# Rebalancing the kernel's tail: the last shared sub-block's low-part split, its projection order, the final additions and the last output stores

A Trainium2 kernel in raw Bass, reviewed for correctness before it was run.

## The reference

~~~python
import numpy as np
import jax
import jax.numpy as jnp
def _softmax(x, axis=-1):
    return jax.nn.softmax(x, axis=axis)
def _gelu(x):
    return jax.nn.gelu(x, approximate=True)
def _silu(x):
    return jax.nn.silu(x)
def _sigmoid(x):
    return jax.nn.sigmoid(x)
def _layernorm(x, axis=-1, eps=1e-05):
    m = jnp.mean(x, axis=axis, keepdims=True)
    v = jnp.var(x, axis=axis, keepdims=True)
    return (x - m) / jnp.sqrt(v + eps)
def _scatter_add(tgt, idx, src, axis=0):
    return tgt.at[idx].add(src)
def _segment_sum(src, seg, n):
    return jax.ops.segment_sum(src, seg, n)
kernel_name = 'mk_flamingo_gated_d1_seqx_r4_4e4fe0'
def setup_inputs(seed: int=0):
    np.random.seed(seed)
    _w = jnp.asarray
    def _rec_inputs():
        import jax
        import jax.numpy as jnp
        _rk = jax.random.key(seed)
        x = 7.22e-05 + 1 * jax.random.normal(jax.random.fold_in(_rk, 1), (2, 1024, 256), jnp.float32)
        _lenS = 1024 - jax.random.randint(jax.random.fold_in(_rk, 7), (2,), 0, max(1, 1024 // 4) + 1, jnp.int32)
        _lenS2 = 64 - jax.random.randint(jax.random.fold_in(_rk, 8), (2,), 0, max(1, 64 // 4) + 1, jnp.int32)
        _ctx_768P = jax.random.normal(jax.random.fold_in(_rk, 11), (2, 16, 192), jnp.float32)
        _ctx_768c = jax.random.dirichlet(jax.random.fold_in(_rk, 511), 0.3 * jnp.ones((16,), jnp.float32), (2, 64))
        _ctx_768t = jnp.einsum('bsk,bkd->bsd', _ctx_768c, _ctx_768P)
        _ctx_768t = _ctx_768t * jax.lax.rsqrt(jnp.mean(jnp.square(_ctx_768t)) + 1e-12) * 0.953939
        ctx_768 = -0.000191848 + 0.999787 * (_ctx_768t + 0.3 * jax.random.normal(jax.random.fold_in(_rk, 611), (2, 64, 192), jnp.float32))
        _g = jax.random.normal(jax.random.fold_in(_rk, 9001), (2, 1), jnp.float32)
        _g = jnp.sign(_g) * jnp.maximum(jnp.abs(_g), 1.0) + (_g == 0) * 1.0
        g_xattn = _g[0]
        g_ffn = _g[1]
        return (x, ctx_768, g_xattn, g_ffn)
    x, ctx_768, g_xattn, g_ffn = _rec_inputs()
    def _L0_xattn_setup():
        import jax, jax.numpy as jnp
        import numpy as np
        DIM = 256
        CTX_DIM = 192
        H = 16
        DH = 64
        INNER = H * DH
        EPS = 1e-05
        def layer_norm(x, gamma, beta):
            mu = jnp.mean(x, axis=-1, keepdims=True)
            var = jnp.mean(jnp.square(x - mu), axis=-1, keepdims=True)
            return (x - mu) * jax.lax.rsqrt(var + EPS) * gamma + beta
        key = jax.random.key(seed)
        ks = jax.random.split(key, 8)
        B, N, M = (4, 512, 512)
        x = jax.random.normal(ks[0], (B, N, DIM), dtype=jnp.float32)
        context = jax.random.normal(ks[1], (B, M, CTX_DIM), dtype=jnp.float32)
        g_x = jnp.ones((DIM,), jnp.float32)
        b_x = jnp.zeros((DIM,), jnp.float32)
        g_c = jnp.ones((CTX_DIM,), jnp.float32)
        b_c = jnp.zeros((CTX_DIM,), jnp.float32)
        Wq = jax.random.normal(ks[2], (DIM, INNER), dtype=jnp.float32) / np.sqrt(DIM)
        Wk = jax.random.normal(ks[3], (CTX_DIM, INNER), dtype=jnp.float32) / np.sqrt(CTX_DIM)
        Wv = jax.random.normal(ks[4], (CTX_DIM, INNER), dtype=jnp.float32) / np.sqrt(CTX_DIM)
        Wo = jax.random.normal(ks[5], (INNER, DIM), dtype=jnp.float32) / np.sqrt(INNER)
        return {'x': x, 'context': context, 'g_x': g_x, 'b_x': b_x, 'g_c': g_c, 'b_c': b_c, 'Wq': Wq, 'Wk': Wk, 'Wv': Wv, 'Wo': Wo}
    _L0_xattn_all = _L0_xattn_setup()
    _L0_xattn_in = {k: v for k, v in _L0_xattn_all.items() if k in ('g_x', 'b_x', 'g_c', 'b_c', 'Wq', 'Wk', 'Wv', 'Wo')}
    del _L0_xattn_all
    def _L0_ffn_setup():
        import jax, jax.numpy as jnp
        import numpy as np
        TOP_K = 2
        def gelu(x):
            return jax.nn.gelu(x, approximate=False)
        key = jax.random.key(seed)
        ks = jax.random.split(key, 6)
        B, L, D, H, E, S = (4, 512, 256, 512, 8, 2)
        sd = 0.02
        return {'x': jax.random.normal(ks[0], (B, L, D), dtype=jnp.float32), 'router_w': jax.random.normal(ks[1], (D, E), dtype=jnp.float32) * sd, 'router_b': jnp.zeros((E,), dtype=jnp.float32), 'w1': jax.random.normal(ks[2], (E, D, H), dtype=jnp.float32) * sd, 'b1': jnp.zeros((E, H), dtype=jnp.float32), 'w2': jax.random.normal(ks[3], (E, H, D), dtype=jnp.float32) * sd, 'b2': jnp.zeros((E, D), dtype=jnp.float32), 'sw1': jax.random.normal(ks[4], (S, D, H), dtype=jnp.float32) * sd, 'sb1': jnp.zeros((S, H), dtype=jnp.float32), 'sw2': jax.random.normal(ks[5], (S, H, D), dtype=jnp.float32) * sd, 'sb2': jnp.zeros((S, D), dtype=jnp.float32)}
    _L0_ffn_all = _L0_ffn_setup()
    _L0_ffn_in = {k: v for k, v in _L0_ffn_all.items() if k in ('router_w', 'router_b', 'w1', 'b1', 'w2', 'b2', 'sw1', 'sb1', 'sw2', 'sb2')}
    del _L0_ffn_all
    return {'x': x, 'ctx_768': ctx_768, 'g_xattn': g_xattn, 'g_ffn': g_ffn, 'L0_xattn_g_x': _L0_xattn_in['g_x'], 'L0_xattn_b_x': _L0_xattn_in['b_x'], 'L0_xattn_g_c': _L0_xattn_in['g_c'], 'L0_xattn_b_c': _L0_xattn_in['b_c'], 'L0_xattn_Wq': _L0_xattn_in['Wq'], 'L0_xattn_Wk': _L0_xattn_in['Wk'], 'L0_xattn_Wv': _L0_xattn_in['Wv'], 'L0_xattn_Wo': _L0_xattn_in['Wo'], 'L0_ffn_router_w': _L0_ffn_in['router_w'], 'L0_ffn_router_b': _L0_ffn_in['router_b'], 'L0_ffn_w1': _L0_ffn_in['w1'], 'L0_ffn_b1': _L0_ffn_in['b1'], 'L0_ffn_w2': _L0_ffn_in['w2'], 'L0_ffn_b2': _L0_ffn_in['b2'], 'L0_ffn_sw1': _L0_ffn_in['sw1'], 'L0_ffn_sb1': _L0_ffn_in['sb1'], 'L0_ffn_sw2': _L0_ffn_in['sw2'], 'L0_ffn_sb2': _L0_ffn_in['sb2']}
def reference(x, ctx_768, g_xattn, g_ffn, L0_xattn_g_x, L0_xattn_b_x, L0_xattn_g_c, L0_xattn_b_c, L0_xattn_Wq, L0_xattn_Wk, L0_xattn_Wv, L0_xattn_Wo, L0_ffn_router_w, L0_ffn_router_b, L0_ffn_w1, L0_ffn_b1, L0_ffn_w2, L0_ffn_b2, L0_ffn_sw1, L0_ffn_sb1, L0_ffn_sw2, L0_ffn_sb2):
    import jax
    import jax.numpy as jnp
    def _L0_xattn_ref(x, context, g_x, b_x, g_c, b_c, Wq, Wk, Wv, Wo):
        import jax, jax.numpy as jnp
        import numpy as np
        DIM = 256
        CTX_DIM = 192
        H = 16
        DH = 64
        INNER = H * DH
        EPS = 1e-05
        def layer_norm(x, gamma, beta):
            mu = jnp.mean(x, axis=-1, keepdims=True)
            var = jnp.mean(jnp.square(x - mu), axis=-1, keepdims=True)
            return (x - mu) * jax.lax.rsqrt(var + EPS) * gamma + beta
        B, N, _ = x.shape
        M = context.shape[1]
        xn = layer_norm(x, g_x, b_x)
        cn = layer_norm(context, g_c, b_c)
        q = (xn @ Wq).reshape(B, N, H, DH).transpose(0, 2, 1, 3)
        k = (cn @ Wk).reshape(B, M, H, DH).transpose(0, 2, 1, 3)
        v = (cn @ Wv).reshape(B, M, H, DH).transpose(0, 2, 1, 3)
        scale = jnp.float32(1.0 / np.sqrt(DH))
        sim = jnp.einsum('bhid,bhjd->bhij', q, k) * scale
        attn = jax.nn.softmax(sim, axis=-1)
        out = jnp.einsum('bhij,bhjd->bhid', attn, v)
        out = out.transpose(0, 2, 1, 3).reshape(B, N, INNER)
        return out @ Wo
    def _L0_ffn_ref(x, router_w, router_b, w1, b1, w2, b2, sw1, sb1, sw2, sb2):
        import jax, jax.numpy as jnp
        import numpy as np
        TOP_K = 2
        def gelu(x):
            return jax.nn.gelu(x, approximate=False)
        B, L, D = x.shape
        E = router_b.shape[0]
        S = sw1.shape[0]
        xf = x.reshape(-1, D)
        sh = gelu(jnp.einsum('nd,sdh->snh', xf, sw1) + sb1[:, None, :])
        shared_out = (jnp.einsum('snh,shd->nd', sh, sw2) + sb2.sum(0)) / S
        gates = xf @ router_w + router_b
        topv, topi = jax.lax.top_k(gates, TOP_K)
        probs = jax.nn.softmax(topv, axis=-1)
        comb = jnp.einsum('nke,nk->ne', jax.nn.one_hot(topi, E, dtype=xf.dtype), probs)
        h = gelu(jnp.einsum('nd,edh->enh', xf, w1) + b1[:, None, :])
        y = jnp.einsum('enh,ehd->end', h, w2) + b2[:, None, :]
        moe_out = jnp.einsum('ne,end->nd', comb, y)
        return (shared_out + moe_out).reshape(B, L, D)
    x = x + jnp.tanh(g_xattn[0]) * _L0_xattn_ref(_layernorm(x, axis=-1), ctx_768, L0_xattn_g_x, L0_xattn_b_x, L0_xattn_g_c, L0_xattn_b_c, L0_xattn_Wq, L0_xattn_Wk, L0_xattn_Wv, L0_xattn_Wo)
    x = x + jnp.tanh(g_ffn[0]) * _L0_ffn_ref(_layernorm(x, axis=-1), L0_ffn_router_w, L0_ffn_router_b, L0_ffn_w1, L0_ffn_b1, L0_ffn_w2, L0_ffn_b2, L0_ffn_sw1, L0_ffn_sb1, L0_ffn_sw2, L0_ffn_sb2)
    return x
_drawn_inputs = setup_inputs
def setup_inputs(seed=0):
    import zlib
    import numpy as np
    out = dict(_drawn_inputs(seed))
    spreads = {'L0_xattn_g_x': (1.0, 0.2),
     'L0_xattn_b_x': (0.0, 0.496),
     'L0_xattn_g_c': (1.0, 0.2),
     'L0_xattn_b_c': (0.0, 0.1),
     'L0_ffn_router_b': (0.0, 0.1),
     'L0_ffn_b1': (0.0, 0.529),
     'L0_ffn_b2': (0.0, 0.1),
     'L0_ffn_sb1': (0.0, 0.498),
     'L0_ffn_sb2': (0.0, 0.1)}
    factors = {}
    for name, (base, spread) in spreads.items():
        noise = np.random.default_rng([zlib.crc32(name.encode()), seed]).standard_normal(out[name].shape)
        drawn = base * np.exp(spread * noise) if base else spread * noise
        out[name] = jnp.asarray(drawn.astype(out[name].dtype))
    for name, factor in factors.items():
        out[name] = (out[name] * factor).astype(out[name].dtype)
    return out
~~~

## The kernel before

This version passed the check below.

Parts that the change does not touch are left out, as marked.

~~~python
import numpy as np
import concourse.bass as bass
from concourse import mybir
from contextlib import ExitStack
F32 = mybir.dt.float32
F32R = mybir.dt.float32r
I32 = mybir.dt.int32
U32 = mybir.dt.uint32
ALU = mybir.AluOpType
ACT = mybir.ActivationFunctionType
AX = mybir.AxisListType
P = 128
BATCH, SEQ, D = 2, 1024, 256
TOK = BATCH * SEQ
NT = TOK // P
TPB = SEQ // P
KD = D // P
H, DH, CTX, CDIM = 16, 64, 64, 192
NPAIR = H // 2
HJ = H * CTX
KC, CK = 2, CDIM // 2
E, S, HID = 8, 2, 512
HC = HID // P
SHC = S * HC
TOPK = 2
SLOT_TILES = TOK * TOPK // P + E - 1
SLOTS = SLOT_TILES * P
SUB = 256
TPS = SUB // P
NSUB = TOK // SUB
EARLY = 6
PAIRS = SHC // 2
BANK = 512
INNER = H * DH
EPS = 1e-5
SCALE = 1.0 / np.sqrt(DH)
BIAS_ROWS = E + S
GROUPS = ((0, 4), (4, 8), (8, NT))
RANK_TILES = NT // 2
RANKED = (slice(0, RANK_TILES), slice(RANK_TILES, NT))
LEAD = 4
GROUP_OUT = 4
NAME_TILES = (E - 1) * NT + SLOT_TILES
NAME = 3
IN_FLIGHT = 4
COPIES = 3
GAP = 32
def build(nc, x, ctx, g_xattn, g_ffn, g_x, b_x, g_c, b_c, Wq, Wk, Wv, Wo,
          router_w, router_b, w1, b1, w2, b2, sw1, sb1, sw2, sb2, out):
    st = ExitStack()
    with st:
        def sb(name, shape, dt=F32):
            return st.enter_context(nc.sbuf_tensor(name, shape, dt))
        def sem(name):
            return st.enter_context(nc.semaphore(name))
        psum = st.enter_context(nc.psum_tensor("psum", [P, 8 * BANK], F32))
        bank = [psum[:, i * BANK:(i + 1) * BANK] for i in range(8)]
        y_rows = nc.dram_tensor("y_rows", [TOK, D], F32, kind="Internal").ap()
        names = nc.dram_tensor("names", [NAME_TILES * P, NAME], F32, kind="Internal").ap()
        y_tok = nc.dram_tensor("y_tok", [TOPK * TOK + NAME_TILES * P, D], F32, kind="Internal").ap()
        HT_WORDS, W_WORDS, SW_WORDS = SHC * SUB, E * HC * D, S * KD * HID
        AT_X = 0
        AT_COLS = AT_X + NT * D
        AT_Y = AT_COLS + 2 * KD * SUB
        AT_YT = AT_Y + 2 * KC * INNER
        AT_W = AT_YT + KD * TOK
        AT_SW = AT_W + 2 * W_WORDS
        AT_STEP = AT_SW + 4 * SW_WORDS
        AT_W2 = AT_STEP + 2 * SUB * 2 + 2 * HT_WORDS
        END = AT_W2 + W_WORDS
        AT_W2_HI = AT_YT + EARLY * KD * SUB - W_WORDS
        assert AT_W2_HI >= AT_COLS
        ALIGN = 32
# ... lines 74 to 83 left out
        A_WORDS = BATCH * KD * HJ
        A = split("A", [P, BATCH, KD, HJ], AT_W, AT_W + A_WORDS)
        VW = split("VW", [P, BATCH, NPAIR, D], AT_W + 2 * A_WORDS, AT_W + 3 * A_WORDS)
# ... lines 87 to 115 left out
        NVEC, NCVEC = SHC + 2 * KD + E * HC, 2 * KC
        PADT, PADE = RANK_TILES // 2, E // 2
# ... lines 118 to 147 left out
        SUB_WORDS = 2 * KD * SUB + 4 * SUB + 2 * HT_WORDS
# ... lines 149 to 157 left out
        PAIR_WORDS = 2 * SUB
# ... lines 159 to 187 left out
        NX, NQ = 4, 2
# ... lines 189 to 245 left out
        STEPS = range(-LEAD, NT + 3)
        LOOP0, LOOP1 = LEAD, NT - LEAD
        ROWS_FIRST = (NT - 2, NT - 1, NT)
        TOGETHER = 4
        WQ_BANK, K_BANKS, VEC_BANK = 1, (5, 6), 7
        WQ_DVE, WQ_ACT = (0, 1), (2, 3)
        WARM, WARM_MORE = 16, 10
        FOLD_BANK, FOLDS = 1, 8
        FOLD_HALVES = (range(0, FOLDS // 2), range(FOLDS // 2, FOLDS))
        V_BANKS = (6, 7)
        VW_BANKS = (4, 5, 0, 1, 6, 7, 2, 3)
        VW_AHEAD, VW_FIRST = 2, 4
        VW_ORDER = ((0, 0), (0, 2), (1, 0), (1, 2), (0, 4), (0, 6), (1, 4), (1, 6))
# ... lines 259 to 270 left out
        SW_PIECES = LOOP1 - LOOP0
        SW_PIECE = 2 * SW_WORDS // SW_PIECES
        SPLIT = 2
# ... lines 274 to 278 left out
        LATER = (0, 1)
        NAMED_FIRST, NAMED_PACE, NAMED_FROM = 4, 2, 4
        DELAY = 3
        HALVES = (range(0, PAIRS // 2), range(PAIRS // 2, PAIRS))
        FIRST_PARTS = (range(0, 1), range(1, 4), range(4, 5), range(5, 7), range(7, 2 * PAIRS))
# ... lines 284 to 287 left out
        UNROLL = 8
# ... lines 289 to 304 left out
        LAST = NSUB - 1
        assert LAST == EARLY + 1
        ACC, LAST_ACC = 6, 2
        GROUPS_OUT = (3, 0, 1, 2)
# ... lines 309 to 314 left out
        def _(sp):
# ... lines 316 to 320 left out
            n = NT // NX
            sp.dma_start(xs_all[:, 0:n, :], x_rows[:, 0:n, :]).then_inc(ld_x[0], 16)
            sp.dma_start(wv_sb[0:CK], Wv.rearrange("(k p) n -> p k n", p=CK)).then_inc(ld_v, 16)
            for i in range(1, NX):
                sp.dma_start(xs_all[:, i * n:(i + 1) * n, :], x_rows[:, i * n:(i + 1) * n, :]).then_inc(ld_x[i], 16)
            sp.dma_start(wo_sb[:, :, :], Wo.rearrange("(c p) n -> p c n", p=P)).then_inc(ld_o, 16)
            sp.dma_start(sw_raw[:, 0:SW_WORDS].rearrange("p (s k n) -> p s k n", s=S, k=KD),
# ... lines 328 to 360 left out
                row = sp.snap(regs[n], min_val=0, max_val=NAME_TILES - 1)
                sp.dma_start(table[:, s, :], name_tiles[at(row)].rearrange("a p c -> p (a c)")
                             ).then_inc(table_loaded[n], 16)
            sp.wait_ge(ye_psum, SLOT_TILES)
            sp.wait_ge(y_stored[0], 16 * ((SLOT_TILES + 1) // 2))
            sp.wait_ge(y_stored[1], 16 * (SLOT_TILES // 2))
            for g in GROUPS_OUT:
                for i in range(TOPK):
                    sp.dma_start(y_got[i][:, group(g), :], y_tiles[i][:, group(g), :]).then_inc(got[g], 16)
            def store_late(c):
                for t in range(c * TPS, (c + 1) * TPS):
                    sp.wait_ge(out_ready, t - EARLY * TPS + 1)
                    sp.dma_start(out_rows[:, t, :], xs_all[:, t, :]).then_inc(out_stored, 16)
            for n, g in enumerate(GROUPS_OUT[1:]):
                sp.wait_ge(summed, n + 2)
                sp.dma_start(out_rows[:, group(g), :], xs_all[:, group(g), :]).then_inc(out_stored, 16)
                if n == 0:
                    store_late(EARLY)
            store_late(LAST)
            sp.wait_ge(out_stored, 16 * (len(GROUPS_OUT) - 1 + NT - EARLY * TPS))
        @block.gpsimd
        def _(pool):
            nc.gpsimd.memset(minus_half[:, :], -0.5).then_inc(consts_a, 1)
            nc.gpsimd.memset(eps_col[:, :], EPS).then_inc(consts_a, 1)
            nc.gpsimd.memset(ones[:, :], 1.0).then_inc(consts_a, 1)
            pool.wait_ge(consts_a, 3)
            nc.gpsimd.affine_select(out=ident[:, :], in_=ones[:, :], compare_op=ALU.is_equal, fill=0.0, base=0,
                                    pattern=[[-1, P]], channel_multiplier=1).then_inc(consts, 1)
            nc.gpsimd.affine_select(out=before[:, :], in_=ones[:, :], compare_op=ALU.is_gt, fill=0.0, base=0,
                                    pattern=[[1, P]], channel_multiplier=-1).then_inc(consts, 1)
            nc.gpsimd.memset(kbd[:, :, :, :], 0.0).then_inc(kv_zeroed, 1)
            pool.wait_ge(cmv_ready, 1)
            nc.gpsimd.tensor_scalar(vec[:, :], mvc[:, 1:2], EPS, None, ALU.add).then_inc(cve_ready, 1)
            pool.wait_ge(cve_ready, 1)
            nc.gpsimd.tensor_tensor(rc[:, :], vec[:, :], minus_half[:, 0:1], ALU.pow).then_inc(crc_ready, 1)
            nc.gpsimd.iota(iota_e_i[:, :], [[1, E]], base=0, channel_multiplier=0).then_inc(counters, 1)
            nc.gpsimd.iota(iota_tile_i[:, :], [[P, NT]], base=0, channel_multiplier=0).then_inc(counters, 1)
# ... lines 398 to 434 left out
            twice(0)
            def step(i, par, has, fixed, turn=False):
                q = 1 - par
                def scale_rows():
# ... lines 439 to 465 left out
                def split_columns():
                    if has(i + 3):
                        pool.wait_ge(xn_hi_ready, i + 4)
                        nc.gpsimd.tensor_tensor(xn_lo[:, q, :, :], xn_raw[:, q, :, :], xn_hi[:, q, :, :].bitcast(F32),
                                                ALU.subtract).then_inc(xn_ready, 1)
                if fixed == 0:
                    split_columns()
# ... lines 473 to 480 left out
                if fixed is None:
                    piece = bass.ds((i - LOOP0) * SW_PIECE, SW_PIECE)
                    pool.wait_ge(sw_hi_ready, i - (LOOP0 - 1))
                    nc.gpsimd.tensor_tensor(sw_s[1][:, piece], sw_raw[:, piece], sw_s[0][:, piece].bitcast(F32),
                                            ALU.subtract).then_inc(sw_ready, 1)
            cols_h, cols_l = early[0]
            def columns_rest(c):
                pool.wait_ge(cols_hi, c + 1)
                nc.gpsimd.tensor_tensor(cols_l[:, :, :, :], yT[:, c * TPS:(c + 1) * TPS, :, :],
                                        cols_h[:, :, :, :].bitcast(F32), ALU.subtract).then_inc(cols_ready, 1)
            turns = [(n, k, t) for n in range(len(RANKED)) for k in range(TOPK) for t in range(NT)[RANKED[n]]]
            def name(first, end):
# ... lines 493 to 502 left out
            for n in range(NAMED_FIRST, len(turns), NAMED_PACE):
                pool.wait_ge(sh_hi, NAMED_FROM + (n - NAMED_FIRST) // NAMED_PACE)
                name(n, n + NAMED_PACE)
            def gather(s):
                pool.wait_ge(table_loaded[s % IN_FLIGHT], 16 * (s // IN_FLIGHT + 1))
                if s == 0:
                    pool.wait_ge(sh_lo, (EARLY - 1) * PAIRS + 1)
                    pool.wait_ge(first_pair_used, 1)
                if s >= 2:
                    pool.wait_ge(xt_psum, s - 1)
                nc.gpsimd.indirect_dma_start(xsl[:, s % 2, :], None, y_rows,
                                             bass.IndirectOffsetOnAxis(ap=table[:, s, 0:1].bitcast(I32), axis=0)
                                             ).then_inc(xsl_loaded[s % 2], 16)
            def scatter(s):
                pool.wait_ge(ye_ready, s + 1)
                nc.gpsimd.indirect_dma_start(y_tok, bass.IndirectOffsetOnAxis(ap=table[:, s, 1:2].bitcast(I32), axis=0),
                                             ysl[:, s % 2, :], None).then_inc(y_stored[s % 2], 16)
            for kept in y_kept:
                pool.wait_ge(kept, 16 * NT // 2)
            gather(0)
            gather(1)
            for s in range(SLOT_TILES):
                if s + 2 < SLOT_TILES:
                    gather(s + 2)
                if s >= 3:
                    scatter(s - 3)
            for s in range(SLOT_TILES - 3, SLOT_TILES):
                scatter(s)
        @block.scalar
        def _(act):
            for n, v in enumerate((g_c, b_c)):
                act.dma_start(cvec_rows[n * KC:(n + 1) * KC, :], v.rearrange("(k p) -> k p", p=CK)).then_inc(ld_cvec, 16)
            act.wait_ge(consts_a, 1)
            nc.scalar.activation(warm[:, :], minus_half[:, 0:1], ACT.Exp)
            at_row = 0
            for v, n in ((sb1.rearrange("s (m p) -> (s m) p", p=P), SHC), (g_x.rearrange("(k p) -> k p", p=P), KD),
                         (b_x.rearrange("(k p) -> k p", p=P), KD), (b1.rearrange("e (m p) -> (e m) p", p=P), E * HC)):
                act.dma_start(vec_rows[at_row:at_row + n, :], v).then_inc(ld_small, 16)
                at_row += n
            act.wait_ge(cvec_psum, 1)
            act.wait_ge(cnt_psum, 1)
            nc.scalar.activation(cvec_col[:, :], bank[0][0:CK, 2 * P:2 * P + NCVEC], ACT.Copy).then_inc(cvec_ready, 1)
            act.wait_ge(cvec_ready, 1)
            for k in range(KC):
                nc.scalar.activation(cnT[0:CK, k, :], bank[0][0:CK, k * P:(k + 1) * P], ACT.Identity,
                                     bias=bc_col[:, k:k + 1], scale=gc_col[:, k:k + 1]).then_inc(cnt_ready, 1)
            def blocks(dst, n, src, scale):
                act.wait_ge(kv_psum, n + 1)
                g = n % 2
                src = src[:, :].rearrange("p (c b j) -> p c b j", c=NPAIR // 2, b=BATCH)
                for a in range(2):
                    rows = slice(a * DH, (a + 1) * DH)
                    nc.scalar.activation(dst[rows, g * 4:(g + 1) * 4, :, a * CTX:(a + 1) * CTX], src[rows],
                                         ACT.Copy, scale=float(scale)).then_inc(kv_ready, 1)
# ... lines 557 to 585 left out
            def gates():
                act.wait_ge(ld_gate, 32)
                nc.scalar.activation(tg[:, :], gate[:, :], ACT.Tanh).then_inc(tg_ready, 1)
            def step(i, par, has, fixed, turn=False):
                q = 1 - par
                def exponentials():
# ... lines 592 to 637 left out
                if fixed is None:
                    act.wait_ge(ld_sw, 32)
                    piece = bass.ds((i - LOOP0) * SW_PIECE, SW_PIECE)
                    nc.scalar.activation(sw_s[0][:, piece], sw_raw[:, piece], ACT.Copy).then_inc(sw_hi_ready, 1)
            def columns(c, buffers):
                nc.scalar.activation(buffers[0][0][:, :, :, :], yT[:, bass.ds(c * TPS, TPS), :, :], ACT.Copy
                                     ).then_inc(cols_hi, 1)
# ... lines 645 to 649 left out
            def w2_copy(e):
# ... lines 651 to 654 left out
                nc.scalar.activation(w2_s[0][:, e, :, :], w2_raw[:, e, :, :], ACT.Copy).then_inc(w2_hi_ready, 1)
            def activations(j, buffers):
                _, stage, _ = buffers
                for u in range(2):
                    last = nc.scalar.activation(stage[:, j % 2, u, :], bank[2 + j][:, u * SUB:(u + 1) * SUB], ACT.Gelu,
                                                bias=sb1_col[:, 2 * j + u:2 * j + u + 1])
                last.then_inc(sh_raw, 1)
            def activations_kept(c, j, buffers):
                _, stage, (hT_h, _) = buffers
                act.wait_ge(sh_raw, c * PAIRS + (j + 1))
                nc.scalar.activation(hT_h[:, 2 * j:2 * j + 2, :], stage[:, j % 2, :, :], ACT.Copy).then_inc(sh_hi, 1)
            def shared(c, buffers, pairs=range(PAIRS), copies=(), ahead=None):
                for j in pairs:
                    act.wait_ge(sh_psum, c * PAIRS + (j + 1))
                    if j == PAIRS - 1 and ahead:
                        ahead()
                    if not (peeled(c) and (c in (0, LAST) and j < 2)):
                        act.wait_ge(sh_lo, c * PAIRS + (j - 1))
                    activations(j, buffers)
                    activations_kept(c, j, buffers)
# ... lines 675 to 719 left out
            def step(s, par, u):
# ... lines 721 to 728 left out
                act.wait_ge(b1_ready, s + 1)
                if not peeled(s) or s >= 1:
                    act.wait_ge(ht_lo, s)
                for m in range(HC):
                    last = nc.scalar.activation(hr[:, m, :], bank[4 + par][:, m * P:(m + 1) * P], ACT.Gelu,
                                                bias=b1_cur[:, par, m:m + 1])
                last.then_inc(ht_raw, 1)
                act.wait_ge(ht_raw, s + 1)
                nc.scalar.activation(hr_hi[:, par, :, :], hr[:, :, :], ACT.Copy).then_inc(ht_hi, 1)
            act.wait_ge(sh_lo, (EARLY - 1) * PAIRS + 2)
            turned(0, 0)
            w2_copy(0)
            routed(act, step)
            output(SLOT_TILES - 2, SLOT_TILES % 2)
            columns(LAST, final)
            output(SLOT_TILES - 1, (SLOT_TILES - 1) % 2)
            shared(EARLY, late)
            shared(LAST, final)
        @block.tensor
        def _(pe):
            pe.wait_ge(consts, 2)
            def warm(times):
                for n in range(times):
                    nc.tensor.transpose(bank[VEC_BANK][:, 0:P], ident[:, :], ident[:, :])
            warm(WARM)
            def context():
                pe.wait_ge(ld_cvec, 32)
                nc.tensor.transpose(bank[0][0:CK, 2 * P:2 * P + NCVEC], cvec_rows[:, :], ident[0:NCVEC, 0:NCVEC]
                                    ).then_inc(cvec_psum, 1)
                pe.wait_ge(cn_ready, 1)
                for k in range(KC):
                    last = nc.tensor.transpose(bank[0][0:CK, k * P:(k + 1) * P], cn[:, k * CK:(k + 1) * CK], ident[:, :])
                last.then_inc(cnt_psum, 1)
            def heads(w, g, out):
                for u in range(4):
                    c = g * 4 + u
                    for k in range(KC):
# ... lines 766 to 806 left out
            def values():
# ... lines 808 to 822 left out
                pe.wait_ge(ld_b2, (2 + 2 * COPIES) * 16)
            def step(i, par, has, fixed, turn=False):
                q = 1 - par
                def weights():
# ... lines 827 to 909 left out
                if has(i):
# ... lines 911 to 915 left out
                    if fixed == 1 or not has(i + 2):
                        output(((pt_lo, VW[0]),), False, True).then_inc(o_psum, 1)
                if fixed == NT:
                    hidden_first(4)
# ... lines 920 to 925 left out
                if has(i) and has(i + 2) and fixed != 1:
                    output(((pt_lo, VW[0]),), False, True).then_inc(o_psum, 1)
                if fixed == NT:
                    project_first(1, range(1))
                    project_first_rest(0, range(1))
            def hidden(c, buffers, pairs=range(PAIRS), parts=None):
                (cols_h, cols_l), _, _ = buffers
                pe.wait_ge(cols_ready, c + 1)
# ... lines 934 to 954 left out
            def later_biases(c):
                pe.wait_ge(cur_ready, turn_of(c) + 1)
                for t in range(TPS):
                    last = nc.tensor.matmul(bank[1][:, t * D:(t + 1) * D], bias_w[:, 1, t * P:(t + 1) * P],
                                            bias_rows[:, :], start=True, stop=True)
                last.then_inc(bias_psum, 1)
            def projection(buffers, acc):
                _, _, (hT_h, hT_l) = buffers
                def products(j, h_part, w_parts, start=False, stop=False, tiles=range(TPS)):
                    for t in tiles:
                        for m in (2 * j, 2 * j + 1):
                            for w_part in w_parts:
                                last = nc.tensor.matmul(bank[acc + t][:, 0:D], h_part[:, m, t * P:(t + 1) * P],
                                                        w_part[:, m, :],
                                                        start=start and m == 2 * j and w_part is w_parts[0],
                                                        stop=stop and m == 2 * j + 1)
                        if stop:
                            last.then_inc(acc_psum, 1)
                    return last
                def add_bias(turn, slot):
                    pe.wait_ge(cur_ready, turn_of(turn) + 1)
                    for t in range(TPS):
                        nc.tensor.matmul(bank[acc + t][:, 0:D], bias_w[:, slot, t * P:(t + 1) * P], bias_rows[:, :],
                                         start=False, stop=False)
                return products, hT_h, hT_l, add_bias
            def project(c, buffers, with_bias=True, with_later=False, acc=ACC, bias=None, ahead=None):
                products, hT_h, hT_l, add_bias = projection(buffers, acc)
                turn, slot = bias or (c, 0)
                if acc == ACC:
                    pe.wait_ge(acc_free, c * TPS + TPS)
                for j in range(PAIRS):
                    if j == PAIRS - 1 and ahead:
                        ahead()
                    pe.wait_ge(sh_hi, c * PAIRS + (j + 1))
                    products(j, hT_h, sw2_s, start=(j == 0))
                    if j == 1 and with_bias:
                        add_bias(turn, slot)
                        if with_later:
                            later_biases(c)
                    if j >= 1:
                        pe.wait_ge(sh_lo, c * PAIRS + j)
                        products(j - 1, hT_l, sw2_s[0:1])
                pe.wait_ge(sh_lo, c * PAIRS + PAIRS)
                products(PAIRS - 1, hT_l, sw2_s[0:1], stop=True)
            def fold_all():
                fold(0)
                fold(1)
            COUNTS = RANK_TILES * E
            def count_choices(n, ahead, totals):
                pe.wait_ge(chosen_ready, n + 1)
                group = chosen[:, RANKED[n], :].rearrange("p t e -> p (t e)")
                nc.tensor.matmul(ahead, before[:, :], group, start=True, stop=True)
                nc.tensor.matmul(totals, ones[:, :], group, start=True, stop=True).then_inc(count_psum, 1)
            def first_counts():
                pe.wait_ge(sub_ready, NT - 1)
                count_choices(0, bank[3][:, 0:COUNTS], bank[3][:, COUNTS:2 * COUNTS])
            def hidden_first(n):
                if n == 0:
                    pe.wait_ge(sw_ready, SW_PIECES)
                if n == 1:
                    pe.wait_ge(rank_read, 1)
                hidden(0, early, parts=[(w // 2, range(w % 2, w % 2 + 1)) for w in FIRST_PARTS[n]])
            def project_first(j, tiles):
                pe.wait_ge(sh_hi, j + 1)
                products(j, hT_h, sw2_s, start=(j == 0), tiles=tiles)
            def project_first_rest(j, tiles):
                pe.wait_ge(sh_lo, j + 1)
                products(j, hT_l, sw2_s[0:1], tiles=tiles)
            products, hT_h, hT_l, _ = projection(early, ACC)
# ... lines 1024 to 1029 left out
            for j in range(2, PAIRS):
                pe.wait_ge(sh_lo, j + 1)
                products(j, hT_l, sw2_s[0:1], stop=(j == PAIRS - 1))
            count_choices(1, bank[0][:, 0:COUNTS], bank[1][:, 0:COUNTS])
            hidden(1, early)
            project(1, early, with_bias=False)
            def shared_step(c, buffers, with_later=False):
                hidden(c, buffers, range(1, 2) if with_later else HALVES[0])
                bias_columns(c, 2 if with_later else 1)
# ... lines 1039 to 1065 left out
            def last_hi(j):
                pe.wait_ge(sh_hi, last_early * PAIRS + (j + 1))
                return products(j, hT_h, sw2_s, start=(j == 0))
            def last_lo(j):
                pe.wait_ge(sh_lo, last_early * PAIRS + (j + 1))
                products(j, hT_l, sw2_s[0:1], stop=(j == PAIRS - 1))
            def last_early_sub():
# ... lines 1073 to 1114 left out
                for m in range(HC):
                    last = nc.tensor.transpose(bank[4 + par][:, m * P:(m + 1) * P], hs[:, m * P:(m + 1) * P], ident[:, :])
                last.then_inc(ht_psum, 1)
            expert, fetch = experts(pe)
            fetch(0, 0)
            last_early_sub()
            pe.wait_ge(w1_ready, E)
            pe.wait_ge(sh_raw, EARLY * PAIRS)
            routed(pe, step)
            give(SLOT_TILES - 2, SLOT_TILES % 2, SLOT_TILES - 2)
            hidden(EARLY, late, range(0, 1))
            give(SLOT_TILES - 1, (SLOT_TILES - 1) % 2, SLOT_TILES - 1)
            hidden(EARLY, late, range(1, PAIRS))
            bias_columns(EARLY, 2)
            hidden(LAST, final)
            pe.wait_ge(ye_ready, SLOT_TILES)
            project(EARLY, late)
            pe.wait_ge(sh_raw, LAST * PAIRS + TPS)
            project(LAST, final, acc=LAST_ACC, bias=(EARLY, 1))
        @block.vector
        def _(dve):
            dve.sem_inc(acc_free, 2)
            nc.vector.memset(b2_rows[:, :], 0.0).then_inc(rows_zeroed, 1)
            dve.wait_ge(ld_ctx, 16)
            nc.vector.bn_stats(stc[:, :], ctx_sb[:, :]).then_inc(cst_ready, 1)
            dve.wait_ge(cst_ready, 1)
            nc.vector.bn_aggr(mvc[:, :], stc[:, :]).then_inc(cmv_ready, 1)
            dve.wait_ge(crc_ready, 1)
            nc.vector.tensor_scalar(cn[:, :], ctx_sb[:, :], mvc[:, 0:1], rc[:, 0:1], ALU.subtract, ALU.mult
                                    ).then_inc(cn_ready, 1)
            TABLES = 10
            def rank_tables():
                for r in (*run_t[0], *run_t[1], *run_e):
                    nc.vector.memset(r[:, :, :] if len(r.shape) == 3 else r[:, :], 0.0).then_inc(tables_ready, 1)
                dve.wait_ge(counters, 4)
                nc.vector.tensor_copy(iota_e[:, :], iota_e_i[:, :]).then_inc(tables_ready, 1)
                nc.vector.tensor_copy(iota_tile[:, :], iota_tile_i[:, :]).then_inc(tables_ready, 1)
# ... lines 1152 to 1155 left out
            def statistics(first, end):
                for t in range(first, end):
                    if t % (NT // NX) == 0:
                        dve.wait_ge(ld_x[t // (NT // NX)], 16)
                    nc.vector.bn_stats(st1[:, t, :], xs_all[:, t, :]).then_inc(st1_ready, 1)
            def moments(first, end):
                for t in range(first, end):
# ... lines 1163 to 1170 left out
            def fold_rest(half):
                for n in FOLD_HALVES[half]:
# ... lines 1173 to 1176 left out
                    nc.vector.tensor_tensor(part[1], bank[FOLD_BANK + n % 4].rearrange("p (c b n) -> p c b n", c=2, b=BATCH),
                                            part[0].bitcast(F32), ALU.subtract).then_inc(fold_lo, 1)
            def fold_and_statistics():
                fold_rest(1)
                statistics(*GROUPS[1])
                moments(*GROUPS[1])
            def values_rest(pieces):
                for n in pieces:
# ... lines 1185 to 1187 left out
                    nc.vector.tensor_tensor(VW[1][:, b, c:c + 2, :], bank[VW_BANKS[n]].rearrange("p (c n) -> p c n", c=2),
                                            VW[0][:, b, c:c + 2, :].bitcast(F32), ALU.subtract).then_inc(vw_lo, 1)
            def small_things():
                dve.wait_ge(ld_b2, (2 + 2 * COPIES) * 16)
# ... lines 1192 to 1197 left out
            def alone():
                dve.wait_ge(consts, 2)
            def step(i, par, has, fixed, turn=False):
                q = 1 - par
                scores = psum[:, (2 + 2 * par) * BANK:(4 + 2 * par) * BANK].rearrange("p (h j) -> p h j", h=H)
# ... lines 1203 to 1224 left out
                if has(i + 4):
# ... lines 1226 to 1232 left out
                    nc.vector.tensor_scalar(zbuf[:, par, :], xs_all[:, at(t), :].rearrange("p a d -> p (a d)"),
                                            mv1[:, at(t), 0:1].rearrange("p a d -> p (a d)"), r1[:, at(t)],
                                            ALU.subtract, ALU.mult).then_inc(z_ready, 1)
                if fixed == -2:
                    statistics(*GROUPS[2])
# ... lines 1238 to 1245 left out
                if has(i):
                    dve.wait_ge(pt_psum, i * 2 + 2)
                    dve.wait_ge(pt_hi_ready, i + 1)
                    nc.vector.tensor_tensor(pt_lo[:, :, :], psum[:, 6 * BANK:8 * BANK].rearrange("p (c n) -> p c n", c=NPAIR),
                                            pt_hi[:, :, :].bitcast(F32), ALU.subtract).then_inc(pt_lo_ready, 1)
                if turn or fixed in ROWS_FIRST:
                    rows()
# ... lines 1253 to 1279 left out
                if has(i + 2):
# ... lines 1281 to 1283 left out
                    nc.vector.tensor_tensor(Eb[par][:, :, :], scores, mx[:, par, :].unsqueeze(2).broadcast_to([P, H, CTX]),
                                            ALU.subtract).then_inc(sub_ready, 1)
                if has(i - 2):
                    alone()
# ... lines 1288 to 1292 left out
            def link(ins):
                count[0] += 1
                ins.then_inc(route, 1)
                dve.wait_ge(route, count[0])
            def columns_rest(c, buffers):
                cols_h, cols_l = buffers[0]
                dve.wait_ge(cols_hi, c + 1)
                nc.vector.tensor_tensor(cols_l[:, :, :, :], yT[:, bass.ds(c * TPS, TPS), :, :],
                                        cols_h[:, :, :, :].bitcast(F32), ALU.subtract).then_inc(cols_ready, 1)
            def hidden_rest(c, j, buffers):
                _, stage, (hT_h, hT_l) = buffers
                dve.wait_ge(sh_hi, c * PAIRS + (j + 1))
                pair = slice(2 * j, 2 * j + 2)
                nc.vector.tensor_tensor(hT_l[:, pair, :], stage[:, j % 2, :, :], hT_h[:, pair, :].bitcast(F32),
                                        ALU.subtract).then_inc(sh_lo, 1)
            def choose(n):
                g = RANKED[n]
                if n == 0:
                    dve.wait_ge(tables_ready, TABLES)
                dve.wait_ge(top_kept, 2 * (n + 1) * RANK_TILES)
                nc.vector.tensor_tensor(dif[:, g], val[:, g, 1], val[:, g, 0], ALU.subtract).then_inc(dif_ready, 1)
                for k in range(TOPK):
                    link(nc.vector.tensor_tensor(oh[:, k, g, :], iota_e[:, :].unsqueeze(1).broadcast_to([P, RANK_TILES, E]),
                                                 idx[:, g, k].unsqueeze(2).broadcast_to([P, RANK_TILES, E]), ALU.is_equal))
                nc.vector.tensor_tensor(chosen[:, g, :], oh[:, 0, g, :], oh[:, 1, g, :], ALU.add).then_inc(chosen_ready, 1)
            def weigh(n):
# ... lines 1319 to 1325 left out
                nc.vector.tensor_scalar(named[:, :, g, 2], prob[:, :, g], tg[:, 1:2], None, ALU.mult
                                        ).then_inc(weights_kept, 1)
            def read_counts(n, ahead, totals):
                g = RANKED[n]
                ahead, totals = (v.rearrange("p (t e) -> p t e", t=RANK_TILES) for v in (ahead, totals))
# ... lines 1331 to 1333 left out
                nc.vector.tensor_copy(run_t[n][0][:, PADT:, :], totals).then_inc(runs_ready, 1)
                nc.vector.tensor_tensor(place[:, g, :], ahead, tot[:, g, :], ALU.subtract).then_inc(rank_read, 1)
            def rank(n):
                g = RANKED[n]
# ... lines 1338 to 1355 left out
            COUNTS = RANK_TILES * E
# ... lines 1357 to 1369 left out
            def bias_split(c, steps=1):
# ... lines 1371 to 1374 left out
                part = bias_w[GAP:2 * GAP, 0:steps, :]
                nc.vector.tensor_tensor(part, src[GAP:2 * GAP], part.bitcast(F32), ALU.subtract).then_inc(cur_ready, 1)
            def add_shared(c, t, done):
                dve.wait_ge(acc_psum, c * TPS + (t + 1))
# ... lines 1379 to 1435 left out
            def w2_rest(e):
                dve.wait_ge(w2_hi_ready, W2_SPLIT.index(e) + 1)
                nc.vector.tensor_tensor(w2_s[1][:, e, :, :], w2_raw[:, e, :, :], w2_s[0][:, e, :, :].bitcast(F32),
                                        ALU.subtract).then_inc(w2_ready, 1)
            def w1_rest(e):
                dve.wait_ge(w1_hi_ready, e + 1)
                nc.vector.tensor_tensor(w1_s[1][:, e, :, :], w1_raw[:, e, :, :], w1_s[0][:, e, :, :].bitcast(F32),
                                        ALU.subtract).then_inc(w1_ready, 1)
            def hidden_rests(c, buffers, with_later=False, rests=(), ahead=None):
                for j in range(PAIRS):
                    hidden_rest(c, j, buffers)
# ... lines 1447 to 1452 left out
                if with_later:
                    add_later(c)
            def rests(c):
                return ([lambda e=e: w1_rest(e) for e in W1_LO.get(c, ())]
                        + [lambda e=e: w2_rest(e) for e in W2_LO.get(c, ())])
# ... lines 1458 to 1468 left out
            def turned(s, par):
                dve.wait_ge(xt_hi, s + 1)
                nc.vector.tensor_tensor(xsT_lo[:, :, :], bank[par][:, 0:D].rearrange("p (k n) -> p k n", k=KD),
                                        xsT_hi[:, :, :].bitcast(F32), ALU.subtract).then_inc(xt_lo, 1)
            def hidden_left(s, par):
                dve.wait_ge(ht_hi, s + 1)
# ... lines 1475 to 1496 left out
            w2_rest(7)
            routed(dve, step, {1: lambda: w2_rest(0), 2: late_start})
            hidden_left(SLOT_TILES - 1, (SLOT_TILES - 1) % 2)
            def add_got(n):
                g = GROUPS_OUT[n]
                dve.wait_ge(got[g], 16 * TOPK)
                nc.vector.tensor_tensor(y_got[0][:, group(g), :], y_got[0][:, group(g), :], y_got[1][:, group(g), :],
                                        ALU.add).then_inc(pair_summed, 1)
                dve.wait_ge(pair_summed, n + 1)
                nc.vector.tensor_tensor(xs_all[:, group(g), :], xs_all[:, group(g), :], y_got[0][:, group(g), :],
                                        ALU.add).then_inc(summed, 1)
            def add_last(c, acc):
                for t in range(TPS):
                    dve.wait_ge(acc_psum, c * TPS + (t + 1))
                    nc.vector.scalar_tensor_tensor(xs_all[:, c * TPS + t, :], bank[acc + t][:, 0:D], half_tg[:, 0:1],
                                                   xs_all[:, c * TPS + t, :], ALU.mult, ALU.add).then_inc(out_ready, 1)
            columns_rest(LAST, final)
            hidden_rests(EARLY, late)
            hidden_rests(LAST, final, rests=[lambda: add_got(0)])
            dve.wait_ge(summed, 1)
            add_got(1)
            add_last(EARLY, ACC)
            add_got(2)
            add_got(3)
            add_last(LAST, LAST_ACC)
_INS = ['x', 'ctx_768', 'g_xattn', 'g_ffn', 'L0_xattn_g_x', 'L0_xattn_b_x', 'L0_xattn_g_c', 'L0_xattn_b_c', 'L0_xattn_Wq',
        'L0_xattn_Wk', 'L0_xattn_Wv', 'L0_xattn_Wo', 'L0_ffn_router_w', 'L0_ffn_router_b', 'L0_ffn_w1', 'L0_ffn_b1',
        'L0_ffn_w2', 'L0_ffn_b2', 'L0_ffn_sw1', 'L0_ffn_sb1', 'L0_ffn_sw2', 'L0_ffn_sb2']
def kernel(**inputs):
    import numpy as _np
    import concourse.bacc as _bacc
    from concourse import mybir as _mybir
    from concourse.bass_utils import run_bass_kernel_spmd as _run
    nc = _bacc.Bacc("TRN2", target_bir_lowering=False, num_devices=1)
    arrays, args = {}, []
    for name in _INS:
        a = _np.ascontiguousarray(inputs[name])
        arrays[f"in_{name}"] = a
        args.append(nc.dram_tensor(f"in_{name}", a.shape, _mybir.dt.from_np(a.dtype), kind="ExternalInput").ap())
    out = nc.dram_tensor("out_0", (BATCH, SEQ, D), F32, kind="ExternalOutput").ap()
# ... lines 1537 to 1540 left out
~~~

## The change

The change shortens the critical path at the end of the kernel. The low-part subtraction of the last shared-expert sub-block moves from the Vector engine to GpSimd, which is idle once the scatters are issued, so the Vector engine can start adding the gathered expert rows sooner. The last projection is finished one token tile at a time, so the first tile's accumulator can be evacuated while the second is still being multiplied. The last two output tiles are stored from the ScalarE queue instead of waiting their turn on SP.

~~~diff
--- before.py
+++ after.py
@@ -375,9 +375,8 @@
                 sp.wait_ge(summed, n + 2)
                 sp.dma_start(out_rows[:, group(g), :], xs_all[:, group(g), :]).then_inc(out_stored, 16)
                 if n == 0:
                     store_late(EARLY)
-            store_late(LAST)
             sp.wait_ge(out_stored, 16 * (len(GROUPS_OUT) - 1 + NT - EARLY * TPS))
         @block.gpsimd
         def _(pool):
             nc.gpsimd.memset(minus_half[:, :], -0.5).then_inc(consts_a, 1)
@@ -527,8 +526,14 @@
                 if s >= 3:
                     scatter(s - 3)
             for s in range(SLOT_TILES - 3, SLOT_TILES):
                 scatter(s)
+            _, final_stage, (final_h, final_l) = final
+            for j in range(PAIRS):
+                pool.wait_ge(sh_hi, LAST * PAIRS + (j + 1))
+                pair = slice(2 * j, 2 * j + 2)
+                nc.gpsimd.tensor_tensor(final_l[:, pair, :], final_stage[:, j % 2, :, :], final_h[:, pair, :].bitcast(F32),
+                                        ALU.subtract).then_inc(sh_lo, 1)
         @block.scalar
         def _(act):
             for n, v in enumerate((g_c, b_c)):
                 act.dma_start(cvec_rows[n * KC:(n + 1) * KC, :], v.rearrange("(k p) -> k p", p=CK)).then_inc(ld_cvec, 16)
@@ -743,8 +748,11 @@
             columns(LAST, final)
             output(SLOT_TILES - 1, (SLOT_TILES - 1) % 2)
             shared(EARLY, late)
             shared(LAST, final)
+            for t in range(LAST * TPS, NT):
+                act.wait_ge(out_ready, t - EARLY * TPS + 1)
+                act.dma_start(out_rows[:, t, :], xs_all[:, t, :]).then_inc(out_stored, 16)
         @block.tensor
         def _(pe):
             pe.wait_ge(consts, 2)
             def warm(times):
@@ -976,14 +984,14 @@
                     for t in range(TPS):
                         nc.tensor.matmul(bank[acc + t][:, 0:D], bias_w[:, slot, t * P:(t + 1) * P], bias_rows[:, :],
                                          start=False, stop=False)
                 return products, hT_h, hT_l, add_bias
-            def project(c, buffers, with_bias=True, with_later=False, acc=ACC, bias=None, ahead=None):
+            def project(c, buffers, with_bias=True, with_later=False, acc=ACC, bias=None, ahead=None, by_tiles=False):
                 products, hT_h, hT_l, add_bias = projection(buffers, acc)
                 turn, slot = bias or (c, 0)
                 if acc == ACC:
                     pe.wait_ge(acc_free, c * TPS + TPS)
-                for j in range(PAIRS):
+                for j in range(PAIRS - 1 if by_tiles else PAIRS):
                     if j == PAIRS - 1 and ahead:
                         ahead()
                     pe.wait_ge(sh_hi, c * PAIRS + (j + 1))
                     products(j, hT_h, sw2_s, start=(j == 0))
@@ -993,10 +1001,19 @@
                             later_biases(c)
                     if j >= 1:
                         pe.wait_ge(sh_lo, c * PAIRS + j)
                         products(j - 1, hT_l, sw2_s[0:1])
+                if by_tiles:
+                    pe.wait_ge(sh_hi, c * PAIRS + PAIRS)
                 pe.wait_ge(sh_lo, c * PAIRS + PAIRS)
-                products(PAIRS - 1, hT_l, sw2_s[0:1], stop=True)
+                if by_tiles:
+                    for t in range(TPS):
+                        tile = range(t, t + 1)
+                        products(PAIRS - 1, hT_h, sw2_s, tiles=tile)
+                        products(PAIRS - 2, hT_l, sw2_s[0:1], tiles=tile)
+                        products(PAIRS - 1, hT_l, sw2_s[0:1], stop=True, tiles=tile)
+                else:
+                    products(PAIRS - 1, hT_l, sw2_s[0:1], stop=True)
             def fold_all():
                 fold(0)
                 fold(1)
             COUNTS = RANK_TILES * E
@@ -1129,9 +1146,9 @@
             hidden(LAST, final)
             pe.wait_ge(ye_ready, SLOT_TILES)
             project(EARLY, late)
             pe.wait_ge(sh_raw, LAST * PAIRS + TPS)
-            project(LAST, final, acc=LAST_ACC, bias=(EARLY, 1))
+            project(LAST, final, acc=LAST_ACC, bias=(EARLY, 1), by_tiles=True)
         @block.vector
         def _(dve):
             dve.sem_inc(acc_free, 2)
             nc.vector.memset(b2_rows[:, :], 0.0).then_inc(rows_zeroed, 1)
@@ -1511,11 +1528,11 @@
                     nc.vector.scalar_tensor_tensor(xs_all[:, c * TPS + t, :], bank[acc + t][:, 0:D], half_tg[:, 0:1],
                                                    xs_all[:, c * TPS + t, :], ALU.mult, ALU.add).then_inc(out_ready, 1)
             columns_rest(LAST, final)
             hidden_rests(EARLY, late)
-            hidden_rests(LAST, final, rests=[lambda: add_got(0)])
+            add_got(0)
+            add_got(1)
             dve.wait_ge(summed, 1)
-            add_got(1)
             add_last(EARLY, ACC)
             add_got(2)
             add_got(3)
             add_last(LAST, LAST_ACC)
~~~

## The check

The check is the build for the chip, then a run in the instruction-level simulator with its race detector on. The run must end, and the outputs must be finite and agree with the reference within bounds. The ways it can end:

A. it passes
B. a data race: two accesses to the same memory (SBUF, PSUM or DRAM) that nothing orders, a PSUM bank conflict among them
C. a semaphore race: a wait that different increments can meet, or an increment or clear that is not ordered with a wait and can change what the wait sees
D. deadlock or hang: instructions wait on each other for ever, whether the build finds the cycle, the simulator stops, or the run times out
E. NaN or inf turns up in an output or on the way
F. wrong values: finite, but they differ from the reference by more than the check allows
G. a read of memory that was never written or still holds another tile's data, or an access out of bounds
H. the build refuses the kernel: no space, an operand or instruction that the hardware rules do not allow, or a check of the builder such as low-precision accumulation
I. the chip stops the program with an error

## The review, before the run

Constants: `PAIRS` = 4, `TPS` = 2, `EARLY` = 6, `LAST` = 7, `NT` = 16.

**Stores.** `out_stored` must reach 16·(3 + 16 − 12) = 112. SP issues three groups and two `EARLY` tiles; ScalarE issues tiles 14 and 15. That is seven DMAs, and the only wait needs all of them. ScalarE waits `out_ready` for 3 and 4. Only the Vector engine increments it, two per `add_last`. Safe.

**Final additions.** `add_got(0)` and `add_got(1)` run before `dve.wait_ge(summed, 1)`, which still precedes `add_last(EARLY, ACC)`. `pair_summed` and `summed` keep their order, and SP's waits of `n + 2` are met. Safe.

**Projection by tiles.** The loop handles j = 0..2: high products 0–2, low products 0–1, and the bias at j = 1. The tail waits `sh_hi` 32 and `sh_lo` 32. Per tile it then adds high 3, low 2 and low 3 with `stop`. No product is lost or repeated, `start` occurs only at j = 0, and `acc_psum` still rises once per tile. Tiles lie in banks 2 and 3, so the Vector engine reads bank 2 while PE writes bank 3. `sh_raw` ≥ 30 still guards reuse of those banks. Safe.

**GpSimd subtraction.** All operands are in SBUF, with the same shapes and bitcast as in `hidden_rest`. GpSimd already does this kind of subtraction for `cols_l`. Stage slot reuse: ScalarE's pair 2 of `LAST` waits `sh_lo` ≥ 29. The Vector engine contributes at most 28, so 29 proves that GpSimd finished pair 0. Likewise 30 proves pair 1. No deadlock: the total is 28 + 4 = 32.

**`sh_lo` with two producers: the least trusted place.** Previously the Vector engine made every late increment in program order, so a count identified a pair. Now it makes those up to 28, and GpSimd makes four more with `.then_inc(sh_lo, 1)`. GpSimd waits only for `sh_hi` at `LAST * PAIRS + (j + 1)`, that is 29 to 32. The question is whether `sh_hi` = 29 implies that the Vector engine has reached 28.

- ScalarE's last `sh_lo` wait in `shared(EARLY, late)` is at j = 3: `c * PAIRS + (j - 1)` = 26.
- For `LAST`, the condition `c in (0, LAST) and j < 2` skips the wait for pairs 0 and 1.
- ScalarE can therefore raise `sh_hi` to 29 and 30 with only 26 Vector increments known.
- PE's `hidden(LAST, final)` needs `cols_ready` from `columns_rest(LAST, final)`, which the Vector engine issues before `hidden_rests(EARLY, late)`. Its bank reuse should depend on `sh_raw`. Neither orders the `EARLY` low parts.
- GpSimd's earlier waits, such as `ye_ready`, do not cover them either.

GpSimd's first two increments are thus unordered with the Vector engine's 27th and 28th. PE runs `project(EARLY, late)` after `hidden(LAST, final)`, and waits `sh_lo` ≥ 27 and then 28 there. The value 27 can be 26 + one GpSimd increment, and 28 can be 26 + two. PE would then read `late`'s `hT_l` for pairs 2 and 3 before it is written.

The Trainium skill's architecture overview says that engines run in parallel and synchronize only through semaphores, so likely timing is no ordering. In the simulated schedule the Vector subtraction probably finishes before ScalarE's two Gelus and copy, so values would probably be right. A race detector should still object to the ambiguous wait. It could instead report the exposed `hT_l` access. A separate semaphore for GpSimd, or a GpSimd wait for `sh_lo` ≥ 28 before its first increment, would close it.

**Numerics.** The arithmetic is the same.

Chances: A 14%, B 9%, C 70%, D 2%, E 1%, F 1%, G 1%, H 2%, I 0%.

Forecast: C

## The result

The version failed with a semaphore race.

~~~text
SemaphoreRace: Pool (I-1412) increments semaphore 212:sh_lo from 29 to 30 and is not ordered after Activation (I-2408)'s wait for it >= 29, which can be met by DVE (I-7218) (incremented it to 27), DVE (I-7220) (incremented it to 28) and also by DVE (I-7218) (incremented it to 27) and this update: on hardware the wait may pass after either.
~~~

## The repair

A later version passed the same check. Against the failing version:

~~~diff
--- before.py
+++ after.py
@@ -522,18 +522,19 @@
             gather(1)
             for s in range(SLOT_TILES):
                 if s + 2 < SLOT_TILES:
                     gather(s + 2)
                 if s >= 3:
                     scatter(s - 3)
             for s in range(SLOT_TILES - 3, SLOT_TILES):
                 scatter(s)
             _, final_stage, (final_h, final_l) = final
+            pool.wait_ge(sh_lo, LAST * PAIRS)
             for j in range(PAIRS):
                 pool.wait_ge(sh_hi, LAST * PAIRS + (j + 1))
                 pair = slice(2 * j, 2 * j + 2)
                 nc.gpsimd.tensor_tensor(final_l[:, pair, :], final_stage[:, j % 2, :, :], final_h[:, pair, :].bitcast(F32),
                                         ALU.subtract).then_inc(sh_lo, 1)
         @block.scalar
         def _(act):
             for n, v in enumerate((g_c, b_c)):
                 act.dma_start(cvec_rows[n * KC:(n + 1) * KC, :], v.rearrange("(k p) -> k p", p=CK)).then_inc(ld_cvec, 16)
~~~

## Why

The fault is that `sh_lo` gained a second producer with no order between the two. The moved loop waits only for `sh_hi` and then increments `sh_lo`:

`pool.wait_ge(sh_hi, LAST * PAIRS + (j + 1))`
`... ALU.subtract).then_inc(sh_lo, 1)`

With `PAIRS` = 4, `EARLY` = 6 and `LAST` = 7, the Vector engine's `hidden_rests(EARLY, late)` makes increments 25 to 28. GpSimd then adds four more. The message says that DVE took the count to 27 and to 28, so these are pairs 2 and 3 of `EARLY`. GpSimd's first increment in that run then went from 28 to 29. The reported one, "from 29 to 30", is its second, at j = 1.

The wait for 29 is ScalarE's at pair 2 of `LAST`, from `act.wait_ge(sh_lo, c * PAIRS + (j - 1))` = 28 + 1. Pairs 0 and 1 of `LAST` skip this wait, because of `c in (0, LAST) and j < 2`. ScalarE therefore raises `sh_hi` to 29 and 30 before it reaches the wait, and those values release GpSimd's first two increments. GpSimd's third needs `sh_hi` = 31, which comes only after the wait. So at most two GpSimd increments can count towards 29.

The Vector engine must then have supplied at least 27. Two sums reach 29:

- 28 from Vector plus one from GpSimd.
- 27 from Vector plus two from GpSimd.

The two ways that the tool lists fit these sums, with GpSimd's first increment, which the message does not name, counted in both. Nothing orders Vector's 28th increment before GpSimd's second. The last `sh_lo` wait that ScalarE passes in `shared(EARLY, late)` is 24 + 2 = 26. PE's waits order nothing here either in the lines shown.

The same gap does not reach PE. In `project(EARLY, late)` the waits are 27 before `products(2, hT_l, ...)` and 28 before `products(3, hT_l, ...)`. By `sh_lo` alone, 27 could be 26 + 1 and 28 could be 26 + 2, but `add_bias` at j = 1 first waits for `cur_ready`, which Vector raises for `EARLY` only after its 28th increment of `sh_lo`. The tool stopped at ScalarE's wait, so no report about PE's waits is shown.

The repair is one line, before GpSimd's loop:

`pool.wait_ge(sh_lo, LAST * PAIRS)`

GpSimd has made none of these four increments at that point, and in the lines shown every other increment of `sh_lo` is Vector's, so only Vector's increments can satisfy the value 28. After it, every GpSimd increment follows all of Vector's. The values 27 and 28 then mean Vector's pairs 2 and 3, and 29 to 32 mean GpSimd's four pairs. GpSimd's second increment may still land before ScalarE's wait for 29 has been read. That no longer matters, because the set that first reaches 29 is fixed. This cures the fault: it orders the two producers' increments.

The line comes after the last `scatter(s)` in GpSimd's code, so it holds up none of the scatters. The repaired version passed, so it causes no deadlock.

The rest of the change has nothing to do with the fault. The stores moved to ScalarE, the `by_tiles` projection and the moved `add_got` calls all stand unchanged in the version that passed. A separate semaphore for GpSimd's four increments, waited on by ScalarE and PE, should also work (not run).

The evidence does not settle whether the failing version's outputs would have been right, since the run stopped at the race.

## On a chip

It should do no harm in this kernel. If GpSimd's first increments overtook Vector's last two, PE would still wait for `cur_ready` in `add_bias` before its waits for 27 and 28, so `late`'s `hT_l` would be written, and ScalarE's wait for 29 would still prove that GpSimd finished pair 0. This rests on the code's counts; the tool says "on hardware the wait may pass after either", in the simulated run Vector came first, and no chip run is shown.

## The review in hindsight

The review forecast C and named the cause. The deciding step was to ask whether `sh_hi` = 29 implies that Vector has reached 28. It found that ScalarE skips the `sh_lo` wait for pairs 0 and 1 of `LAST`, so only 26 is known. Of its two proposed cures, "a GpSimd wait for `sh_lo` ≥ 28 before its first increment" is the line that the repair adds. Its remark that the Vector subtraction would probably finish first agrees with the message, where DVE reaches 27 and 28 before GpSimd counts.

One step was narrower than it looks. On ScalarE's wait the review says "The Vector engine contributes at most 28, so 29 proves that GpSimd finished pair 0." That is true and does protect the stage slot. It only asked what memory the wait guards, though, not which sets of increments could meet it. Listing the sums, 28 + 1 and 27 + 2, would have shown that this wait is ambiguous, and it is the one that the tool reported. The review placed the ambiguity, and an exposed read of `hT_l`, only at PE's waits for 27 and 28, and wrongly: PE's `cur_ready` wait in `add_bias` at j = 1 already follows all of Vector's increments of `sh_lo`.

## What to carry to other kernels

When part of a counted sequence moves to another engine, the shared semaphore's values may stop naming a particular piece of work unless something still enforces the order of the two producers' increments. For each wait, list every sum of the two producers' increments that can reach its value, using what each producer and the waiting engine have themselves waited for. Here a wait by the new producer for the old one's final count, before its first increment, restored the meaning. A wait that guards its own buffer correctly can still be ambiguous to the race detector.
